# A change to a kernel

A Trainium2 kernel in Tile for eight cores. Each change is traced through the code before it is run; then its result is given, and at the end why.

## The inputs

From the reference program:

~~~python
kernel_name = 'mk_seq_preln_d1_jaxref_r4_11a00e'
~~~

The reference program's inputs, by name, type and shape, before any split over the cores:

~~~text
L0_attn_x: bfloat16 [2, 2048, 1024]
L0_attn_Wq_d: bfloat16 [1024, 12]
L0_attn_bq_d: bfloat16 [12]
L0_attn_W_qk: bfloat16 [12, 128]
L0_attn_b_qk: bfloat16 [128]
L0_attn_Wkv_d: bfloat16 [1024, 4]
L0_attn_bkv_d: bfloat16 [4]
L0_attn_Wv_u: bfloat16 [4, 1024]
L0_attn_bv_u: bfloat16 [1024]
L0_attn_Wo: bfloat16 [1024, 1024]
L0_attn_bo: bfloat16 [1024]
L0_ffn_lora_A: bfloat16 [8, 16, 1024]
L0_ffn_lora_B: bfloat16 [8, 1024, 16]
L0_ffn_W: bfloat16 [1024, 1024]
L0_ffn_bias: bfloat16 [1024]
L0_ffn_lora_weights: bfloat16 [8]
~~~

## The kernel

This version passes the check below. Lines that stand in the diff are not repeated here, as marked.

~~~python
from contextlib import ExitStack
import numpy as np
import ml_dtypes
import concourse.bass as bass
from concourse import mybir
F32 = mybir.dt.float32
BF = mybir.dt.bfloat16
I16 = mybir.dt.int16
I32 = mybir.dt.int32
AF = mybir.ActivationFunctionType
OP = mybir.AluOpType
AX = mybir.AxisListType
ALPHA, GAMMA, FIT = 0.50390625, 0.25, 0.7535041
SAFE_SCORE = 70.0
ALL = [list(range(8))]
CORES = ("core_a", "core_b", "hbm")
bf = ml_dtypes.bfloat16
def input_shard_spec():
    return {
        "L0_attn_x": ("core_a", ("core_b", "hbm"), None),
        "L0_ffn_W": (None, CORES),
        "L0_ffn_lora_A": (None, None, CORES),
# ... lines 23 to 29 stand in the diff
        for l in range(4):
            selk[1 + l, 32 * j + l] = 0.5 if j < 3 else 64.0
        selk[0, 32 * j + 4] = 1.0 if j < 3 else 184.0
    selk[0, 96 + 5] = 16256.0
    selk[0, 96 + 6] = 0.6640625
    selk[0, 96 + 7] = shift
# ... lines 36 to 41 stand in the diff
    f[96:100, 0] = 1.0 / np.log(2.0)
# ... lines 43 to 60 stand in the diff
        ps = es.enter_context(tc.tile_pool(name="ps", bufs=1, space=bass.MemoryType.PSUM))
        es.enter_context(tc.manual_schedule())
        def bank(tag, dt=F32, n=1, bufs=1):
            w = 512 * n * (1 if dt == F32 else 2)
            return ps.tile([128, w], dt, tag=tag, bufs=bufs, name="ps" + tag)
        def psA(dt=F32):
            return bank("A", dt, 2, 2)
        def psD(dt=F32):
            return bank("D", dt, 1, 2)
        def psV(dt=F32):
            return bank("V", dt)
        def psE(dt=F32):
            return bank("E", dt)
# ... lines 74 to 212 stand in the diff
        with tc.collective(replica_groups=ALL, shared_outs=[knall[:]], sems=1) as cc:
# ... lines 214 to 280 stand in the diff
        weff = cp.tile([128, 8, 1024], BF, name="weff")
        wcomb = cp.tile([128, 1024], BF, name="wcomb")
        brow = cp.tile([1, 1024], BF, name="brow")
        hold = {}
        def w_bt():
            coef = cp.tile([128, 1], F32, name="coef")
            POOL.tensor_scalar(coef[:], coefb[:], 2.0, None, OP.mult)
            POOL.tensor_scalar(a_s[:], a_sb[:], coef[:], None, OP.mult)
            p = psE(BF)
            for c in range(8):
                PE.transpose(p[:, c * 128 : (c + 1) * 128], b2[:, c, :, :].rearrange("p n r -> p (n r)"), ident)
            DVE.tensor_copy(bt[:].rearrange("k (p c) -> k c p", c=8), p[:].rearrange("k (c p) -> k c p", c=8))
        def w_eff(h):
            p = psE()
            for q in range(4):
                PE.matmul(p[:, q * 128 : (q + 1) * 128], w_sb[:, h * 4 + q, :], ident, start=(q == 0), stop=False,
                          skip_group_check=True)
            PE.matmul(p[:], a_s[:], bt[:, h * 512 : (h + 1) * 512], start=False, stop=True, skip_group_check=True)
            DVE.tensor_copy(wsh[:, h * 512 : (h + 1) * 512], p[:])
        def w_gather():
            with tc.collective(replica_groups=ALL, shared_outs=[weff[:]], sems=1) as cc:
                (recv,) = cc.sems
                cc.remote_dma_broadcast_einops(weff[:], wsh[:], remote_sem=recv, repeat="R p f -> S p R f")
                cc.wait_inc(recv, 16, acquire=[weff[:]])
        def w_vb():
            p = psE(BF)
            for c in range(8):
                PE.transpose(p[:, c * 4 : c * 4 + 4], wv_sb[:, c * 128 : (c + 1) * 128], ident[0:4, 0:4])
            wvt = cp.tile([128, 8, 4], BF, name="wvt")
            DVE.tensor_copy(wvt[:], p[:, 0:32].rearrange("p (c l) -> p c l", c=8))
            for a in range(2):
                w4 = wvb[:, 528 * a : 528 * a + 640].rearrange("p (j s) -> p j s", s=160)
                for h in range(4):
                    POOL.tensor_scalar(w4[:, :, h * 4 : h * 4 + 4], wvt[:, a * 4 : a * 4 + 4, :], maskb[:, h : h + 1],
                                       None, OP.mult)
        def w_comb(h, q):
            if q == 0:
                hold["p"] = psE()
            p = hold["p"]
            for c in range(q * 2, q * 2 + 2):
                PE.matmul(p[:], wvb[:, c * 128 : (c + 1) * 128], wo_sb[:, c, h * 512 : (h + 1) * 512],
                          start=(c == 0), stop=(c == 7))
            if q == 3:
                DVE.tensor_copy(wcomb[:, h * 512 : (h + 1) * 512], p[:])
        def w_brow(h, q):
            if q == 0:
                hold["p"] = psE()
            p = hold["p"]
            for c in range(q * 2, q * 2 + 2):
                PE.matmul(p[0:1, :], bv_sb[:, c : c + 1], wo_sb[:, c, h * 512 : (h + 1) * 512],
                          start=(c == 0), stop=(c == 7))
# ... lines 332 to 404 stand in the diff
        cur = {}
        def scores(m):
            tt, s = m // 24, m % 24
            A = psA()
            units = [((2 * s + u) // 3, (2 * s + u) % 3) for u in range(2)]
            for u, (kc, j) in enumerate(units):
                PE.matmul(A[:, u * 512 : (u + 1) * 512], kf[32 * j : 32 * j + 32, kc * 128 : (kc + 1) * 128],
                          qf[32 * j : 32 * j + 32, tt, :], start=True, stop=True)
            for kc in range(16):
                if dstep(tt, kc) == s:
                    D = psD()
                    PE.matmul(D[:], kf[96:128, kc * 128 : (kc + 1) * 128], qf[96:128, tt, :], start=True, stop=True)
                    if kc % 2 == 0:
                        cur["u"] = wk.tile([128, 2, 512], I16, name="u", tag="u", bufs=3)
                    DVE.tensor_scalar(cur["u"][:, kc % 2, :], D[:], 0.0, None, OP.max)
                    if kc % 2 == 1:
                        expd(tt, kc // 2)
            P = wk.tile([128, 1024], BF, name="P", tag="P", bufs=13)
            ACT.activation(P[:], A[:], AF.Exp)
            Ps[m] = (P, units)
        def dstep(tt, kc):
            return kc * 3 // 2 if tt < T - 1 else kc * 5 // 4
        def expd(tt, q):
            u = cur["u"][:].rearrange("p k f -> p (k f)")
            z = wk.tile([128, 1024], I16, name="z", tag="z", bufs=3)
            e = wk.tile([128, 1024], I16, name="e", tag="e", bufs=6)
            d = wk.tile([128, 1024], BF, name="d", tag="d", bufs=6)
            DVE.tensor_scalar(z[:], u, 127, 0x3F80, OP.bitwise_and, OP.bitwise_or)
            DVE.tensor_scalar(e[:], u, -128, None, OP.bitwise_and)
            POOL.tensor_tensor(d[:], u.bitcast(BF), z[:].bitcast(BF), OP.mult)
            Ds[tt, q] = (e, d)
        def av(m):
            tt, s = m // 24, m % 24
            if s == 0:
                V[tt] = psV()
            v = V[tt]
            q = s // 3
            e, d = Ds[tt, q]
# ... lines 443 to 458 stand in the diff
            DVE.transpose(vt[:].rearrange("p c l -> p (c l)"), V[tt][:])
            DVE.reciprocal(rec[:], vt[:, :, 4])
            DVE.tensor_tensor(ctx[:].rearrange("p t h l -> p h t l"),
# ... lines 462 to 474 stand in the diff
                if f:
                    f()
                    busy = True
            done = 0
            while queue and (queue[0][1] <= m or m >= N) and done < (1 if busy else 2):
                k, _ = queue.pop(0)
                av(k)
# ... lines 482 to 494 stand in the diff
        for f in bg:
            if f:
                f()
~~~

## The check

Each version is built for the chip and then run in the instruction-level simulator with its race detector on. The run must end, and the outputs must be finite and agree with the reference within bounds. A version can fail by a data race, a semaphore race, a deadlock, NaN or inf, wrong values, a read of memory that it has not written, or a refusal by the build. The simulator fills memory that was never written with NaN and refuses most reads of bytes that still belong to an earlier tile. Tile gives a tile its slot at its first write; tiles of one tag take their slots in the order in which the code first writes them, while other ready work may be reordered; a deadlock over slots is found when the kernel is built.

## Change 1, to the kernel above

~~~diff
--- before.py
+++ after.py
@@ -23,7 +23,7 @@
     }
 def _constants():
     shift = round(-128.0 * np.log2(FIT) * 4) / 4
-    c1 = np.zeros((128, 300), np.float32)
+    c1 = np.zeros((128, 428), np.float32)
     c1[:, 0:128] = np.eye(128)
     selk = c1[0:5, 128:256]
     for j in range(4):
@@ -36,6 +36,8 @@
     for l in range(4):
         c1[l, 256 + l] = 2.0
     c1[4, 260:288] = 1.0
+    for g in range(1, 4):
+        c1[0:13, 300 + 32 * g : 313 + 32 * g] = np.eye(13)
     c1 = c1.astype(bf)
     f = np.zeros((128, 5), np.float32)
     f[:, 0] = 1.0
@@ -43,18 +45,21 @@
     for h in range(4):
         f[32 * h : 32 * h + 32, 1 + h] = 1.0
     c1[:, 288:298] = f.view(np.uint16).view(bf)
-    wqc = np.zeros((13, 8, 4, 32), np.float32)
-    wqc[12, :, :, 5] = 1.0
-    wqc[12, :, :, 7] = 1.0
-    return c1, wqc.reshape(13, 1024).astype(bf)
+    wqc = np.zeros((128, 8, 4, 32), np.float32)
+    for g in range(1, 4):
+        wqc[32 * g + 12, :, :, 5] = 1.0
+        wqc[32 * g + 12, :, :, 7] = 1.0
+    pair = np.tile(np.eye(64, dtype=np.float32) / 1024, (2, 2))
+    return c1, wqc.reshape(128, 1024).astype(bf), pair
 def kernel(tc, ins, outs):
     nc = tc.nc
     PE, ACT, DVE, POOL = nc.tensor, nc.scalar, nc.vector, nc.gpsimd
-    c1_np, wqc_np = _constants()
+    c1_np, wqc_np, pair_np = _constants()
     c_1 = nc.inline_tensor(c1_np, name="c_1")
     c_wq = nc.inline_tensor(wqc_np, name="c_wq")
+    c_pair = nc.inline_tensor(pair_np, name="c_pair")
     x_d = ins["L0_attn_x"].rearrange("a s d -> (a s) d")
-    out_d = outs[0].rearrange("b s d -> (b s) d").rearrange("(c t p) f -> t p c f", c=8, t=4, p=128)
+    out_d = outs[0].rearrange("b s d -> (b s) d").rearrange("(c t p) (h f) -> t h p c f", c=8, t=8, p=64, h=2)
     with ExitStack() as es:
         cp = es.enter_context(tc.tile_pool(name="const", bufs=1))
         wk = es.enter_context(tc.tile_pool(name="work", bufs=2))
@@ -74,139 +79,126 @@
         ACT.preload_act_table_set("natural_log_exp_and_others")
         bsel = nc.tensor.partition_id() // 4
         x_sb = [cp.tile([128, 1024], BF, name=f"x{t}") for t in range(4)]
-        c1 = cp.tile([128, 300], BF, name="c1")
+        c1 = cp.tile([128, 428], BF, name="c1")
         ident = c1[:, 0:128]
         selk = c1[0:5, 128:256]
         selv = c1[0:32, 256:288]
+        repl = c1[0:13, 300:428]
         qsc = c1[:, 288:290].bitcast(F32)
         maskb = c1[:, 290:298].bitcast(F32)
-        wd = cp.tile([128, 8, 17], BF, name="wd")
+        wd = cp.tile([128, 8, 18], BF, name="wd")
         bd = cp.tile([128, 17], BF, name="bd")
         wqk = cp.tile([13, 128], BF, name="wqk")
-        wq = cp.tile([13, 8, 4, 32], BF, name="wq")
+        wq = cp.tile([128, 8, 4, 32], BF, name="wq")
+        POOL.memset(wd[:, :, 12:13], 0.0)
+        POOL.memset(wd[:, :, 17:18], 1.0 / 1024)
+        POOL.memset(bd[:, 12:13], 1.0)
         nc.sync.dma_start(out=x_sb[0][:], in_=x_d[0:128, :])
         ACT.dma_start(out=c1[:], in_=c_1[:, :])
+        ACT.dma_start(out=wd[:, :, 0:12], in_=ins["L0_attn_Wq_d"].rearrange("(p c) n -> p c n", p=128))
+        ACT.dma_start(out=wd[:, :, 13:17], in_=ins["L0_attn_Wkv_d"].rearrange("(p c) n -> p c n", p=128))
         nc.sync.dma_start(out=x_sb[1][:], in_=x_d[128:256, :])
-        ACT.dma_start(out=wd[:, :, 0:12], in_=ins["L0_attn_Wq_d"].rearrange("(c p) n -> p c n", p=128))
         nc.sync.dma_start(out=x_sb[2][:], in_=x_d[256:384, :])
-        ACT.dma_start(out=wd[:, :, 12:16], in_=ins["L0_attn_Wkv_d"].rearrange("(c p) n -> p c n", p=128))
         nc.sync.dma_start(out=x_sb[3][:], in_=x_d[384:512, :])
         nc.sync.dma_start(out=bd[:, 0:12], in_=ins["L0_attn_bq_d"][None, :].broadcast_to([128, 12]))
         nc.sync.dma_start(out=bd[:, 13:17], in_=ins["L0_attn_bkv_d"][None, :].broadcast_to([128, 4]))
-        nc.sync.dma_start(out=wq[:].rearrange("k h j r -> k (h j r)"), in_=c_wq[:, :])
         nc.sync.dma_start(out=wqk[0:12, :], in_=ins["L0_attn_W_qk"][:, :])
         nc.sync.dma_start(out=wqk[12:13, :], in_=ins["L0_attn_b_qk"][None, :])
-        w_sb = cp.tile([128, 8, 128], BF, name="w_sb")
-        nc.sync.dma_start(out=w_sb[:], in_=ins["L0_ffn_W"].rearrange("(c p) d -> p c d", p=128))
-        a_sb = cp.tile([128, 128], BF, name="a_sb")
-        nc.sync.dma_start(out=a_sb[:], in_=ins["L0_ffn_lora_A"].rearrange("n r d -> (n r) d"))
-        coefb = cp.tile([128, 1], BF, name="coefb")
-        nc.sync.dma_start(out=coefb[:], in_=ins["L0_ffn_lora_weights"][:, None].broadcast_to([8, 16]))
-        b_sb = cp.tile([128, 8, 128], BF, name="b_sb")
-        nc.sync.dma_start(out=b_sb[:], in_=ins["L0_ffn_lora_B"].rearrange("n (p c) r -> p n (c r)", p=128))
-        wo_sb = wk.tile([128, 8, 1024], BF, name="wo_sb", tag="ev")
-        nc.sync.dma_start(out=wo_sb[:], in_=ins["L0_attn_Wo"].rearrange("(c p) d -> p c d", p=128))
-        wv_sb = cp.tile([4, 1024], BF, name="wv_sb")
-        nc.sync.dma_start(out=wv_sb[:], in_=ins["L0_attn_Wv_u"][:, :])
-        bv_sb = cp.tile([128, 8], BF, name="bv_sb")
-        nc.sync.dma_start(out=bv_sb[:], in_=ins["L0_attn_bv_u"].rearrange("(c p) -> p c", p=128))
-        bo_sb = cp.tile([1, 1024], BF, name="bo_sb")
-        nc.sync.dma_start(out=bo_sb[:], in_=ins["L0_attn_bo"][None, :])
-        fb = cp.tile([128, 1024], BF, name="fb")
-        nc.sync.dma_start(out=fb[:], in_=ins["L0_ffn_bias"][None, :].broadcast_to([128, 1024]))
+        nc.sync.dma_start(out=wq[:].rearrange("k h j r -> k (h j r)"), in_=c_wq[:, :])
         eps = cp.tile([128, 1], F32, name="eps")
         POOL.memset(eps[:], 1e-5)
         onesd = cp.tile([128, 128], BF, name="onesd")
         POOL.memset(onesd[:], 1.0 / 1024)
-        POOL.memset(wd[:, :, 16:17], 1.0 / 1024)
+        wdc = cp.tile([128, 8, 18], BF, name="wdc")
+        POOL.memset(wdc[:, :, 17:18], 1.0 / 1024)
+        cb = cp.tile([128, 4, 128], BF, name="cb")
+        POOL.memset(cb[:], 0.0)
         ones = cp.tile([128, 128], BF, name="ones")
         POOL.memset(ones[:], 1.0)
-        cb = cp.tile([128, 4, 17], BF, name="cb")
-        POOL.memset(cb[:, :, 12:13], 1.0)
-        wvb = cp.tile([128, 1168], BF, name="wvb")
-        POOL.memset(wvb[:], 0.0)
         ss = cp.tile([128, 4], F32, name="ss")
         junk = cp.tile([128, 1024], BF, name="junk")
-        xT = [wk.tile([128, 8, 128], BF, name="xT", tag=("x1T" if t < 2 else "x1c")) for t in range(4)]
+        xT = [wk.tile([128, 8, 128], BF, name="xT", tag="P", bufs=13) for t in range(4)]
         pm = psE()
-        wdc = cp.tile([128, 8, 17], BF, name="wdc")
         cps = psV()
+        def down(t):
+            for c in range(8):
+                PE.matmul(cps[:, t * 32 : t * 32 + 18], xT[t][:, c, :], wdc[:, c, :], start=(c == 0), stop=(c == 7))
         for t in range(4):
             tr = (psD, psD, psA, psA)[t](BF)
+            xv = x_sb[t][:].rearrange("p (k c) -> p c k", c=8)
             for c in range(8):
-                PE.transpose(tr[:, c * 128 : (c + 1) * 128], x_sb[t][:, c * 128 : (c + 1) * 128], ident)
+                PE.transpose(tr[:, c * 128 : (c + 1) * 128], xv[:, c, :], ident)
             if t == 0:
                 for c in range(8):
-                    PE.matmul(pm[:, 0:17], onesd[:], wd[:, c, :], start=(c == 0), stop=(c == 7))
+                    PE.matmul(pm[:, 0:17], onesd[:], wd[:, c, 0:17], start=(c == 0), stop=(c == 7))
             ACT.activation(junk[:], x_sb[t][:], AF.Square, accum_out=ss[:, t : t + 1])
             DVE.tensor_copy(xT[t][:].rearrange("p c t -> p (c t)"), tr[:, 0:1024])
             if t == 0:
-                DVE.tensor_tensor(wdc[:, :, 0:16], wd[:, :, 0:16],
-                                  pm[:, None, 0:16].broadcast_to([128, 8, 16]), OP.subtract)
-                POOL.tensor_copy(wdc[:, :, 16:17], wd[:, :, 16:17])
+                DVE.tensor_tensor(wdc[:, :, 0:17], wd[:, :, 0:17],
+                                  pm[:, None, 0:17].broadcast_to([128, 8, 17]), OP.subtract)
+            if t == 2:
+                PE.matmul(pm[:, 128:256], repl, wqk[:], start=True, stop=True, skip_group_check=True)
+                for a in range(2):
+                    DVE.tensor_copy(wq[:, a * 4 : a * 4 + 4, :, 0:4],
+                                    pm[:, 128:256].rearrange("k (a j b l) -> k a b j l", a=2, j=4, b=4)[:, a])
             if t >= 1:
-                for s in ([0, 1] if t == 1 else [t]):
-                    for c in range(8):
-                        PE.matmul(cps[:, s * 32 : s * 32 + 17], xT[s][:, c, :], wdc[:, c, :],
-                                  start=(c == 0), stop=(c == 7))
-        for a in range(2):
-            POOL.tensor_copy(wq[:, a * 4 : a * 4 + 4, :, 0:4],
-                             wqk[:].rearrange("k (a j b l) -> k a b j l", a=2, j=4, b=4)[:, a])
+                down(t - 1)
+        down(3)
         wsq = cp.tile([13, 128], BF, name="wsq")
         POOL.tensor_tensor(wsq[:], wqk[:], wqk[:], OP.mult)
         cv = cps[:, 0:128].rearrange("p (t n) -> p t n", t=4)
+        mm = cp.tile([128, 4], F32, name="mm")
         mu = cp.tile([128, 4], F32, name="mu")
-        DVE.tensor_copy(mu[:], cv[:, :, 16])
-        m2 = cp.tile([128, 4], F32, name="m2")
-        DVE.tensor_tensor(m2[:], mu[:], mu[:], OP.mult)
         var = cp.tile([128, 4], F32, name="var")
-        DVE.scalar_tensor_tensor(var[:], ss[:], 1.0 / 1024, m2[:], OP.mult, OP.subtract)
         r1 = cp.tile([128, 4], F32, name="r1")
+        cf = cp.tile([128, 4, 17], F32, name="cf")
+        DVE.tensor_copy(mu[:], cv[:, :, 17])
+        DVE.tensor_tensor(mm[:], mu[:], mu[:], OP.mult)
+        DVE.scalar_tensor_tensor(var[:], ss[:], 1.0 / 1024, mm[:], OP.mult, OP.subtract)
         ACT.activation(r1[:], var[:], AF.Ln, bias=eps[:])
         ACT.activation(r1[:], r1[:], AF.Exp, scale=-0.5)
-        cf = cp.tile([128, 4, 16], F32, name="cf")
-        DVE.tensor_tensor(cf[:], cv[:, :, 0:16], r1[:, :, None].broadcast_to([128, 4, 16]), OP.mult)
-        DVE.tensor_tensor(cb[:, :, 13:17], cf[:, :, 12:16], bd[:, None, 13:17].broadcast_to([128, 4, 4]), OP.add)
-        DVE.tensor_tensor(cb[:, :, 0:12], cf[:, :, 0:12], bd[:, None, 0:12].broadcast_to([128, 4, 12]), OP.add)
-        pk = psD(BF)
-        for t in range(4):
-            PE.transpose(pk[0:5, t * 128 : (t + 1) * 128], cb[:, t, 12:17], ident)
+        DVE.tensor_tensor(cf[:], cv[:, :, 0:17], r1[:, :, None].broadcast_to([128, 4, 17]), OP.mult)
+        DVE.tensor_tensor(cb[:, :, 0:5], cf[:, :, 12:17], bd[:, None, 12:17].broadcast_to([128, 4, 5]), OP.add)
+        DVE.tensor_tensor(cb[:, :, 32:128].rearrange("p t (g n) -> p t g n", g=3)[:, :, :, 0:13],
+                          cf[:, :, None, 0:13].broadcast_to([128, 4, 3, 13]),
+                          bd[:, None, None, 0:13].broadcast_to([128, 4, 3, 13]), OP.add)
         pq = psD(BF)
         for t in range(4):
-            PE.transpose(pq[0:13, t * 128 : (t + 1) * 128], cb[:, t, 0:13], ident)
-        km = cp.tile([5, 512], BF, name="km")
-        DVE.tensor_copy(km[:], pk[0:5, 0:512])
+            PE.transpose(pq[:, t * 128 : (t + 1) * 128], cb[:, t, :], ident)
+        cq = cp.tile([128, 512], BF, name="cq")
+        DVE.tensor_copy(cq[:], pq[:, 0:512])
         kall = cp.tile([5, 8, 512], BF, name="kall")
         with tc.collective(replica_groups=ALL, shared_outs=[kall[:]], sems=1) as cc:
             (recv,) = cc.sems
-            cc.remote_dma_broadcast_einops(kall[:], km[:], remote_sem=recv, repeat="R p f -> S p R f")
+            cc.remote_dma_broadcast_einops(kall[:], cq[0:5, :], remote_sem=recv, repeat="R p f -> S p R f")
             cc.wait_inc(recv, 16, acquire=[kall[:]])
-        cq = cp.tile([13, 512], BF, name="cq")
-        ACT.copy(cq[:], pq[0:13, 0:512])
-        sqc = cp.tile([128, 4, 17], F32, name="sqc")
-        DVE.tensor_tensor(sqc[:], cb[:], cb[:], OP.mult)
+        qf = cp.tile([128, 8, 512], BF, name="qf")
+        def q_mm(dsts):
+            for hb in range(8):
+                for g, (tt, dst) in enumerate(dsts):
+                    r = slice(32 + 32 * g, 45 + 32 * g)
+                    PE.matmul(dst[:, hb * 64 : (hb + 1) * 64], wq[r, hb, :, :].rearrange("k j r -> k (j r)"),
+                              cq[r, tt * 64 : (tt + 1) * 64], start=(hb == 0), stop=(hb == 7), skip_group_check=True)
+        qa, qb = psA(), psA()
+        qd, qd2, qe, qv_ = psD(), psD(), psE(), psV()
+        q_mm([(0, qa[:, 0:512]), (1, qa[:, 512:1024]), (4, qd)])
+        ACT.activation(qf[:, 0:2, :].rearrange("p a f -> p (a f)"), qa[:], AF.Copy, scale=qsc)
+        DVE.tensor_scalar(qf[:, 4, :], qd[:], qsc, None, OP.mult)
+        sqc = cp.tile([128, 4, 45], F32, name="sqc")
         nr = cp.tile([128, 2, 4], F32, name="nr")
-        DVE.tensor_reduce(nr[:, 0, :], sqc[:, :, 0:13], AX.X, OP.add)
-        DVE.tensor_reduce(nr[:, 1, :], sqc[:, :, 13:17], AX.X, OP.add)
         nrm = cp.tile([128, 2], BF, name="nrm")
+        DVE.tensor_tensor(sqc[:], cb[:, :, 0:45], cb[:, :, 0:45], OP.mult)
+        DVE.tensor_reduce(nr[:, 0, :], sqc[:, :, 32:45], AX.X, OP.add)
+        DVE.tensor_reduce(nr[:, 1, :], sqc[:, :, 1:5], AX.X, OP.add)
         DVE.tensor_reduce(nrm[:], nr[:], AX.X, OP.max)
-        pn = psE()
-        PE.matmul(pn[0:1, 0:128], ones[0:13, 0:1], wsq[:], start=True, stop=True)
+        q_mm([(2, qb[:, 0:512]), (3, qb[:, 512:1024]), (5, qd2)])
+        PE.matmul(qe[0:1, 0:128], ones[0:13, 0:1], wsq[:], start=True, stop=True)
         for s in range(2):
-            PE.matmul(pn[0:1, 128 + s * 128 : 256 + s * 128], nrm[:, s : s + 1], ident, start=True, stop=True)
-        qf = cp.tile([128, 8, 512], BF, name="qf")
-        def q_mm(tt, dst):
-            for hb in range(8):
-                PE.matmul(dst[:, hb * 64 : (hb + 1) * 64], wq[:, hb, :, :].rearrange("k j r -> k (j r)"),
-                          cq[:, tt * 64 : (tt + 1) * 64], start=(hb == 0), stop=(hb == 7), skip_group_check=True)
-        for g in range(2):
-            pa = psA()
-            q_mm(2 * g, pa[:, 0:512])
-            q_mm(2 * g + 1, pa[:, 512:1024])
-            ACT.activation(qf[:, 2 * g : 2 * g + 2, :].rearrange("p a f -> p (a f)"), pa[:], AF.Copy, scale=qsc)
+            PE.matmul(qe[0:1, 128 + s * 128 : 256 + s * 128], nrm[:, s : s + 1], ident, start=True, stop=True)
+        ACT.activation(qf[:, 2:4, :].rearrange("p a f -> p (a f)"), qb[:], AF.Copy, scale=qsc)
         sm = cp.tile([1, 8], F32, name="sm")
         wn = cp.tile([1, 32], F32, name="wn")
-        DVE.tensor_reduce(sm[:, 0:2], pn[0:1, 128:384].rearrange("p (s f) -> p s f", s=2), AX.X, OP.max)
+        DVE.tensor_reduce(sm[:, 0:2], qe[0:1, 128:384].rearrange("p (s f) -> p s f", s=2), AX.X, OP.max)
         kn = cp.tile([1, 2], BF, name="kn")
         DVE.tensor_copy(kn[:], sm[:, 1:2].broadcast_to([1, 2]))
         knall = cp.tile([1, 8, 2], BF, name="knall")
@@ -214,67 +206,86 @@
             (recv2,) = cc.sems
             cc.remote_dma_broadcast_einops(knall[:], kn[:], remote_sem=recv2, repeat="R p f -> S p R f")
             cc.wait_inc(recv2, 16, acquire=[knall[:]])
-        DVE.tensor_reduce(wn[:], pn[0:1, 0:128].rearrange("p (h l) -> p h l", l=4), AX.X, OP.add)
+        DVE.tensor_reduce(wn[:], qe[0:1, 0:128].rearrange("p (h l) -> p h l", l=4), AX.X, OP.add)
         DVE.tensor_reduce(sm[:, 2:3], wn[:], AX.X, OP.max)
         DVE.tensor_tensor(sm[:, 3:4], sm[:, 2:3], sm[:, 0:1], OP.mult)
+        DVE.tensor_scalar(qf[:, 5, :], qd2[:], qsc, None, OP.mult)
         kf = cp.tile([128, 2048], BF, name="kf")
-        for g in range(2):
-            pa = psA()
-            for s in range(2):
-                PE.matmul(pa[:, s * 512 : (s + 1) * 512], selk, kall[:, bass.ds(bsel * 4 + 2 * g + s, 1), :],
-                          start=True, stop=True)
-            if g == 0:
-                ACT.copy(kf[:, 0:1024], pa[:])
+        ka, kb = psA(), psA()
+        for g in range(4):
+            dst = (ka, kb)[g // 2][:, (g % 2) * 512 : (g % 2) * 512 + 512]
+            PE.matmul(dst, selk, kall[:, bass.ds(bsel * 4 + g, 1), :], start=True, stop=True)
+            if g % 2 == 0:
+                ACT.copy(kf[:, g * 512 : (g + 1) * 512], dst)
             else:
-                DVE.tensor_copy(kf[:, 1024:2048], pa[:])
+                DVE.tensor_copy(kf[:, g * 512 : (g + 1) * 512], dst)
+        qe2 = psE()
+        q_mm([(6, qe2), (7, qv_)])
+        DVE.tensor_scalar(qf[:, 6, :], qe2[:], qsc, None, OP.mult)
+        ACT.activation(qf[:, 7, :], qv_[:], AF.Copy, scale=qsc)
         flag = cp.tile([1, 1], I32, name="flag")
         DVE.tensor_reduce(sm[:, 4:5], knall[:].rearrange("p r f -> p (r f)"), AX.X, OP.max)
         DVE.tensor_scalar(flag[:], sm[:, 4:5], sm[:, 3:4], 4.0 * SAFE_SCORE * SAFE_SCORE, OP.mult, OP.is_gt)
-        def q_rest(tt):
-            pd = psD()
-            q_mm(tt, pd)
-            DVE.tensor_scalar(qf[:, tt, :], pd[:], qsc, None, OP.mult)
-        for tt in range(4, 8):
-            q_rest(tt)
+        need = nc.values_load(flag[:], min_val=0, max_val=1)
+        with tc.If(need):
+            qall = qf[:].rearrange("p a f -> p (a f)")
+            with tc.For_i(0, 64) as i:
+                qs = wk.tile([128, 64], BF, name="qs")
+                DVE.tensor_copy(qs[:], qall[:, bass.ds(i * 64, 64)])
+                mx = wk.tile([64, 4, 4], F32, name="mx")
+                for j in range(4):
+                    rows = slice(32 * j, 32 * j + 4)
+                    for g in range(2):
+                        pa = psA()
+                        for s in range(2):
+                            PE.matmul(pa[0:64, s * 512 : (s + 1) * 512], qs[rows, :],
+                                      kf[rows, (2 * g + s) * 512 : (2 * g + s + 1) * 512], start=True, stop=True)
+                        DVE.tensor_reduce(mx[:, j, g : g + 1], pa[0:64, :], AX.X, OP.max)
+                    DVE.tensor_tensor(mx[:, j, 2:3], mx[:, j, 0:1], mx[:, j, 1:2], OP.max)
+                z4 = wk.tile([64, 128], BF, name="z4")
+                DVE.memset(z4[:], 0.0)
+                DVE.tensor_scalar(z4[:, 4:128:32], mx[:, :, 2], -1.0, None, OP.mult)
+                DVE.tensor_scalar(z4[:, 100:101], mx[:, 3, 2:3], -np.log(2.0) / 128, None, OP.mult)
+                DVE.tensor_copy(z4[:, 102:103], z4[:, 100:101])
+                pd = psD()
+                PE.matmul(pd[:, 0:64], z4[:], ident[0:64, 0:64], start=True, stop=True)
+                DVE.tensor_tensor(qall[:, bass.ds(i * 64, 64)], qs[:], pd[:, 0:64], OP.add)
         v_act = cp.tile([128, 16, 32], BF, name="v_act")
         v_al = cp.tile([128, 16, 32], BF, name="v_al")
         v_ga = cp.tile([128, 16, 32], BF, name="v_ga")
-        pv = psE()
-        for c in range(16):
-            PE.matmul(pv[:, c * 32 : (c + 1) * 32], kf[0:32, c * 128 : (c + 1) * 128], selv,
-                      start=(c == 0), stop=(c == 15), skip_group_check=True)
-        DVE.tensor_copy(v_act[:].rearrange("p c l -> p (c l)"), pv[:])
-        DVE.tensor_scalar(v_al[:], v_act[:], ALPHA, None, OP.mult)
-        DVE.tensor_scalar(v_ga[:], v_act[:], GAMMA, None, OP.mult)
-        need = nc.values_load(flag[:], min_val=0, max_val=1)
-        with tc.If(need):
-            qv = qf[:].rearrange("p a (h s) -> p a h s", h=8)
-            for t in range(4):
-                mx = wk.tile([128, 4, 8], F32, name="mx")
-                for j in range(4):
-                    for hb in range(8):
-                        part = wk.tile([128, 2], F32, name="part")
-                        qs = wk.tile([128, 128], BF, name="qs")
-                        rows = slice(32 * j, 32 * j + 4)
-                        DVE.tensor_copy(qs[rows, :].rearrange("p (a s) -> p a s", a=2), qv[rows, 2 * t : 2 * t + 2, hb, :])
-                        for g in range(2):
-                            pa = psA()
-                            for s in range(2):
-                                PE.matmul(pa[:, s * 512 : (s + 1) * 512], qs[rows, :],
-                                          kf[rows, (2 * g + s) * 512 : (2 * g + s + 1) * 512], start=True, stop=True)
-                            DVE.tensor_reduce(part[:, g : g + 1], pa[:], AX.X, OP.max)
-                        DVE.tensor_reduce(mx[:, j, hb : hb + 1], part[:], AX.X, OP.max)
-                z4 = wk.tile([128, 8, 128], BF, name="z4")
-                POOL.memset(z4[:], 0.0)
-                for j in range(4):
-                    DVE.tensor_scalar(z4[:, :, 32 * j + 4], mx[:, j, :], -1.0 if j < 3 else -np.log(2.0) / 128, None,
-                                      OP.mult)
-                DVE.tensor_copy(z4[:, :, 102], z4[:, :, 100])
-                for hb in range(8):
-                    pd = psD()
-                    PE.matmul(pd[:, 0:128], z4[:, hb, :], ident, start=True, stop=True)
-                    DVE.tensor_tensor(qv[:, 2 * t : 2 * t + 2, hb, :], qv[:, 2 * t : 2 * t + 2, hb, :],
-                                      pd[:, 0:128].rearrange("p (a s) -> p a s", a=2), OP.add)
+        def v_feat():
+            pv = psE()
+            for c in range(16):
+                PE.matmul(pv[:, c * 32 : (c + 1) * 32], kf[0:32, c * 128 : (c + 1) * 128], selv,
+                          start=(c == 0), stop=(c == 15), skip_group_check=True)
+            DVE.tensor_copy(v_act[:].rearrange("p c l -> p (c l)"), pv[:])
+            DVE.tensor_scalar(v_al[:], v_act[:], ALPHA, None, OP.mult)
+            DVE.tensor_scalar(v_ga[:], v_act[:], GAMMA, None, OP.mult)
+        w_sb = cp.tile([128, 8, 128], BF, name="w_sb")
+        a_sb = cp.tile([128, 128], BF, name="a_sb")
+        coefb = cp.tile([128, 1], BF, name="coefb")
+        b_sb = cp.tile([128, 8, 128], BF, name="b_sb")
+        wo_sb = cp.tile([128, 8, 1024], BF, name="wo_sb")
+        wv_sb = cp.tile([4, 1024], BF, name="wv_sb")
+        bv_sb = cp.tile([128, 8], BF, name="bv_sb")
+        bo_sb = cp.tile([1, 1024], BF, name="bo_sb")
+        fb = cp.tile([128, 512], BF, name="fb")
+        x2 = cp.tile([128, 8, 512], BF, name="x2")
+        pair = cp.tile([128, 128], F32, name="pair")
+        POOL.tensor_copy(w_sb[0:1, 0, 0:1], knall[0:1, 0, 0:1])
+        nc.sync.dma_start(out=w_sb[:], in_=ins["L0_ffn_W"].rearrange("(c p) d -> p c d", p=128))
+        nc.sync.dma_start(out=a_sb[:], in_=ins["L0_ffn_lora_A"].rearrange("n r d -> (n r) d"))
+        nc.sync.dma_start(out=coefb[:], in_=ins["L0_ffn_lora_weights"][:, None].broadcast_to([8, 16]))
+        nc.sync.dma_start(out=b_sb[:], in_=ins["L0_ffn_lora_B"].rearrange("n (p c) r -> p n (c r)", p=128))
+        nc.sync.dma_start(out=wv_sb[:], in_=ins["L0_attn_Wv_u"][:, :])
+        nc.sync.dma_start(out=wo_sb[:], in_=ins["L0_attn_Wo"].rearrange("(c p) d -> p c d", p=128))
+        nc.sync.dma_start(out=bv_sb[:], in_=ins["L0_attn_bv_u"].rearrange("(c p) -> p c", p=128))
+        nc.sync.dma_start(out=bo_sb[:], in_=ins["L0_attn_bo"][None, :])
+        nc.sync.dma_start(out=pair[:], in_=c_pair[:, :])
+        nc.sync.dma_start(out=fb[:], in_=ins["L0_ffn_bias"].rearrange("(h f) -> h f", h=2)[:, None, :].broadcast_to([2, 64, 512]))
+        x_h = x_d.rearrange("(t p) (h f) -> h p t f", p=64, h=2)
+        for h in range(2):
+            nc.sync.dma_start(out=x2[h * 64 : h * 64 + 64], in_=x_h[h])
         bt = cp.tile([128, 1024], BF, name="bt")
         a_s = cp.tile([128, 128], BF, name="a_s")
         wsh = cp.tile([128, 1024], BF, name="wsh")
@@ -332,73 +343,75 @@
             if q == 3:
                 DVE.tensor_tensor(brow[:, h * 512 : (h + 1) * 512], p[0:1, :], bo_sb[:, h * 512 : (h + 1) * 512], OP.add)
         b2 = cp.tile([128, 8, 8, 16], BF, name="b2")
-        POOL.tensor_copy(b2[:].rearrange("p c n r -> p n c r"), b_sb[:].rearrange("p n (c r) -> p n c r", c=8))
-        bg = [None] * 4 + [w_bt, None, lambda: w_eff(0), lambda: w_eff(1), w_gather, w_vb, None, None]
+        wvb = cp.tile([128, 1168], BF, name="wvb")
+        def w_pre():
+            POOL.memset(wvb[:], 0.0)
+            POOL.tensor_copy(b2[:].rearrange("p c n r -> p n c r"), b_sb[:].rearrange("p n (c r) -> p n c r", c=8))
+        bg = [None, v_feat] + [None] * 8 + [w_pre] + [None] * 3 + [w_bt] + [None] * 3 + [lambda: w_eff(0), None, None]
+        bg += [lambda: w_eff(1), None, None, w_gather, w_vb, None, None, None]
         for f in (w_comb, w_brow):
             for h in range(2):
                 for q in range(4):
                     bg.append(lambda f=f, h=h, q=q: f(h, q))
-        evs = {}
-        ctxTs = {}
-        def epilogue(t, p0, p1):
-            n = p1 - p0
-            r = slice(p0, p1)
-            x1 = wk.tile([128, 1024], BF, name="x1")
-            x1c = wk.tile([128, 1024], BF, name="x1c", tag="x1c")
-            xb = wk.tile([128, 1024], BF, name="xb")
-            ms = wk.tile([128, 2], F32, name="ms")
-            x1T = wk.tile([128, 8, 128], BF, name="x1T", tag="x1T")
-            st = wk.tile([128, 8], F32, name="st")
-            osb = wk.tile([128, 1024], BF, name="osb")
+                bg += [None, None]
+        def epilogue(t, ctxT):
+            x1 = wk.tile([128, 512], BF, name="x1")
+            x1c = wk.tile([128, 512], BF, name="x1c")
+            xb = wk.tile([128, 512], BF, name="xb")
+            x1T = wk.tile([128, 4, 128], BF, name="x1T")
+            st = wk.tile([128, 4], F32, name="st")
+            osb = wk.tile([128, 512], BF, name="osb")
             gj = wk.tile([128, 128], F32, name="gj")
-            ctxT = ctxTs[t]
-            def e3(h):
-                sl = slice(h * 512, (h + 1) * 512)
+            def e3():
                 p = psE()
-                PE.matmul(p[r, :], ctxT[:, r], wcomb[:, sl], start=True, stop=False)
-                PE.matmul(p[r, :], ones[0:1, 0:n], brow[:, sl], start=False, stop=True)
-                DVE.scalar_tensor_tensor(x1[r, sl], p[r, :], 1.0, x_sb[t][r, sl], OP.mult, OP.add,
-                                         accum_out=ms[r, h : h + 1])
-                POOL.tensor_tensor(xb[r, sl], x1[r, sl], fb[r, sl], OP.add)
+                for h in range(2):
+                    PE.matmul(p[h * 64 : h * 64 + 64, :], ctxT[:], wcomb[:, h * 512 : (h + 1) * 512],
+                              start=True, stop=False, skip_group_check=True)
+                for h in range(2):
+                    PE.matmul(p[h * 64 : h * 64 + 64, :], ones[0:1, 0:64], brow[:, h * 512 : (h + 1) * 512],
+                              start=False, stop=True, skip_group_check=True)
+                DVE.scalar_tensor_tensor(x1[:], p[:], 1.0, x2[:, t, :], OP.mult, OP.add, accum_out=st[:, 0:1])
+                POOL.tensor_tensor(xb[:], x1[:], fb[:], OP.add)
             def e4():
-                DVE.tensor_scalar(st[r, 0:1], ms[r, 0:1], ms[r, 1:2], 1.0 / 1024, OP.add, OP.mult)
-                DVE.tensor_scalar(x1c[r, :], x1[r, :], st[r, 0:1], None, OP.subtract)
+                p = psE()
+                PE.matmul(p[:, 0:1], pair[:], st[:, 0:1], start=True, stop=True)
+                DVE.tensor_scalar(x1c[:], x1[:], p[:, 0:1], None, OP.subtract)
             def e4b():
                 p = psE(BF)
-                for c in range(8):
-                    PE.transpose(p[:, c * 128 : c * 128 + n], x1c[r, c * 128 : (c + 1) * 128], ident[r, r])
-                DVE.tensor_copy(x1T[:, :, 0:n], p[:].rearrange("p (c t) -> p c t", c=8)[:, :, 0:n])
+                for c in range(4):
+                    PE.transpose(p[:, c * 128 : (c + 1) * 128], x1c[:, c * 128 : (c + 1) * 128], ident)
+                DVE.tensor_copy(x1T[:].rearrange("p c t -> p (c t)"), p[:, 0:512])
             def e5():
                 p = psE()
-                for c in range(8):
-                    PE.matmul(p[r, 0:n], x1T[:, c, 0:n], x1T[:, c, 0:n], start=(c == 0), stop=(c == 7))
-                DVE.tensor_tensor_reduce(gj[r, 0:n], p[r, 0:n], ident[r, r], 1.0 / 1024, 0.0, OP.mult, OP.add,
-                                         st[r, 3:4])
-                ACT.activation(st[r, 5:6], st[r, 3:4], AF.Ln, bias=eps[r, :])
-                ACT.activation(st[r, 6:7], st[r, 5:6], AF.Exp, scale=-0.5)
-            def e7(h, q):
-                sl = slice(h * 512, (h + 1) * 512)
+                for c in range(4):
+                    PE.matmul(p[:, 0:128], x1T[:, c, :], x1T[:, c, :], start=(c == 0), stop=(c == 3))
+                DVE.tensor_tensor_reduce(gj[:], p[:, 0:128], ident, 1.0, 0.0, OP.mult, OP.add, st[:, 1:2])
+            def e6():
+                p = psE()
+                PE.matmul(p[:, 0:1], pair[:], st[:, 1:2], start=True, stop=True)
+                ACT.activation(st[:, 2:3], p[:, 0:1], AF.Ln, bias=eps[:])
+                ACT.activation(st[:, 3:4], st[:, 2:3], AF.Exp, scale=-0.5)
+            def e7(q):
                 if q == 0:
                     hold["f"] = psE()
                 p = hold["f"]
                 for c in range(q * 2, q * 2 + 2):
-                    PE.matmul(p[r, :], x1T[:, c, 0:n], weff[:, c, sl], start=(c == 0), stop=(c == 7))
+                    for h in range(2):
+                        PE.matmul(p[h * 64 : h * 64 + 64, :], x1T[:, c % 4, (c // 4) * 64 : (c // 4) * 64 + 64],
+                                  weff[:, c, h * 512 : (h + 1) * 512], start=(c == 0), stop=(c == 7),
+                                  skip_group_check=True)
                 if q == 3:
-                    DVE.scalar_tensor_tensor(osb[r, sl], p[r, :], st[r, 6:7], xb[r, sl], OP.mult, OP.add)
+                    DVE.scalar_tensor_tensor(osb[:], p[:], st[:, 3:4], xb[:], OP.mult, OP.add)
             def e8():
-                if p0 == 0:
-                    evs[t] = wk.tile([128, 8, 1024], BF, name="ev", tag="ev")
-                ev = evs[t]
-                with tc.collective(replica_groups=ALL, shared_outs=[ev[r]], sems=1) as cc:
+                ev = wk.tile([128, 8, 512], BF, name="ev", bufs=3)
+                with tc.collective(replica_groups=ALL, shared_outs=[ev[:]], sems=1) as cc:
                     (recv,) = cc.sems
-                    cc.remote_dma_broadcast_einops(ev[r], osb[r, :], remote_sem=recv, repeat="R p f -> S p R f")
-                    cc.wait_inc(recv, 16, acquire=[ev[r]])
-                nc.sync.dma_start(out=out_d[t][r], in_=ev[r])
-            steps = [lambda: e3(0), None, lambda: e3(1), None, e4, None, e4b, None, e5]
-            for h in range(2):
-                for q in range(4):
-                    steps.append(lambda h=h, q=q: e7(h, q))
-            return steps + [None, e8]
+                    cc.remote_dma_broadcast_einops(ev[:], osb[:], remote_sem=recv, repeat="R p f -> S p R f")
+                    cc.wait_inc(recv, 16, acquire=[ev[:]])
+                for h in range(2):
+                    nc.sync.dma_start(out=out_d[t, h], in_=ev[h * 64 : h * 64 + 64])
+            return [None, None, e3, None, e4, None, e4b, None, e5, None, e6] + [
+                lambda q=q: e7(q) for q in range(4)] + [None, e8]
         LAG = 9
         T = 8
         Ps, Ds, V = {}, {}, {}
@@ -443,16 +456,14 @@
             work = []
             for h, x, w in ((0, e, v_al), (0, d, v_ga), (1, e, v_al), (1, d, v_ga)):
                 work.append((3, w[:, 2 * q + h, :], x[:].bitcast(BF)[:, h * 512 : (h + 1) * 512]))
-            dv = (work[0:1], work[1:3], work[3:4])[s % 3]
+            dv = ([], work[0:2], work[2:4])[s % 3]
             P, units = Ps.pop(m)
             mm = dv[0:1] + [(j, v_act[:, kc, :], P[:, u * 512 : (u + 1) * 512]) for u, (kc, j) in enumerate(units)]
             for j, w, x in mm + dv[1:]:
                 PE.matmul(v[32 * j : 32 * j + 32, :], w, x, start=(tt, j) not in cur, stop=False, skip_group_check=True)
                 cur[tt, j] = 1
         def finish(tt):
-            t, half = tt // 2, tt % 2
-            if half == 0:
-                ctxTs[t] = wk.tile([128, 128], BF, name="ctxT")
+            ctxT = wk.tile([128, 64], BF, name="ctxT")
             vt = wk.tile([128, 16, 32], F32, name="vt")
             rec = wk.tile([128, 16], F32, name="rec")
             ctx = wk.tile([128, 2, 8, 4], BF, name="ctx")
@@ -462,13 +473,14 @@
                               vt[:].rearrange("p (h t) l -> p h t l", t=2)[:, :, :, 0:4],
                               rec[:].rearrange("p (h t) -> p h t", t=2)[:, :, :, None].broadcast_to([128, 8, 2, 4]),
                               OP.mult)
-            DVE.transpose(ctxTs[t][:, half * 64 : half * 64 + 64], ctx[:].rearrange("p t h l -> p (t h l)"))
+            DVE.transpose(ctxT[:], ctx[:].rearrange("p t h l -> p (t h l)"))
+            return ctxT
         N = 24 * T
         queue = []
         for m in range(N + 40):
             if m < N:
                 scores(m)
-                queue.append((m, m + LAG + (2 if m % 24 == 0 and m else 0)))
+                queue.append((m, m + LAG + (2 if m % 24 == 0 and m else 0) - max(0, (m - N + 24) // 4)))
             busy = False
             if bg and m >= 1:
                 f = bg.pop(0)
@@ -482,13 +494,7 @@
                 done += 1
                 if k % 24 == 23:
                     tt = k // 24
-                    finish(tt)
-                    if tt == 6:
-                        bg += epilogue(3, 0, 64)
-                    elif tt == 7:
-                        bg += epilogue(3, 64, 128)
-                    elif tt % 2 == 1:
-                        bg += epilogue(tt // 2, 0, 128)
+                    bg += epilogue(tt, finish(tt))
                     break
             if m >= N and not queue:
                 break
~~~

### Trace

1. Hunks, in order.
 - Constants: `c1` grows to 428 columns with three shifted 13-row identities. `wqc` becomes 128 rows, and `pair` (fp32 [128,128]) is new. `out_d` is cut t=8, p=64, h=2.
 - Prologue: `wd`/`wdc` get 18 columns and row order `(p c)`. `cb` is [128,4,128], `xT` moves to tag "P", and the repl matmul writes `pm[:, 128:256]`. One transposed `cq` feeds both the K gather and Q.
 - Q: `q_mm` uses row groups 32/64/96 into banks of A, D, E and V.
 - Safe path: rewritten as `tc.For_i(0, 64)`.
 - Late loads: `wo_sb` goes to const; `x2` and `pair` are new; `fb` is halved.
 - `bg` is spread with Nones. The epilogue runs per `tt` on 64 tokens by two halves. `ev` is [128,8,512] with bufs=3, and `ctxT` is [128,64] per `tt`.
 - `dv` is split 0/2/2, and the lag shrinks at the end.

2. Feature order. `wd` row p*8+c sits at partition p, chunk c. `xv = ..."p (k c) -> p c k"` picks column k*8+c, which the transpose puts on partition k. The two agree.
 Column 12: `POOL.memset(wd[:, :, 12:13], 0.0)` gives mean 0, so `wdc` is 0 there and `cf` is 0. `POOL.memset(bd[:, 12:13], 1.0)` then yields the constant 1. Column 17 of `wdc` is 1/1024, so `cv[:, :, 17]` is the mean. Every `wdc` column has a writer (0:17 by DVE, 17 by POOL).

3. `cb`: columns 0:5 are [1, kv], the row order `selk` expects (row 0 constant). Columns 32+32g..+13 are q and the 1, and the rest is the memset zero. After the transposes, `cq[0:5]` is the old `km`, and rows 32g+i are q. Norms read 32:45 and 1:5 of `sqc`, which match.

4. `wq`: `repl` is K=13, M=128, so `pm` row 32g+i equals `wqk[i]`. The copy shape is [128,4,4,4] on both sides and touches only 0:4. The ones at 5 and 7 come from the DMA, row 32g+12. `pm[:, 128:256]` with start clears the bank's bits after the 0:17 group has ended; the Trainium skill's PSUM page says data survives such a clear, and nothing accumulates there afterwards.

5. Do row tiles collide in `q_mm`? The skill warns that different row tiles must not write one bank together. Call 1: rows 32→A0 half 0, 64→A0 half 1, 96→D. Call 2: the other A buffer's two banks and the other D. Call 3: 32→E, 64→V. Each row group has a bank of its own within a call.
 Slots: tr0, tr1, pq, qd, qd2 take D slots 0,1,0,1,0. `ka` waits for the ACT read of `qa`, `kb` for that of `qb`, and both reads precede the kf copies on ACT. PE's `qe` work needs `nrm`, which needs `qd` read on DVE, which needs only call 1. `qd2` waits for the DVE copy of `pq`, already queued. No cycle.

6. Safe path: 64 blocks of 64 columns make 4096 = 8*512. Each block is wholly written into `qs`, and `mx` columns 0..2 are written before being read. `z4` columns 4, 36, 68, 100 are set, then 100 is rewritten and 102 copied, matching the old scales. The matmul is K=64, M=128, N=64. The step argument of `For_i` is omitted; whether it has a default is not printed, so nothing rests on it.

7. Space, in bytes with 32-byte rounding. Const: the prologue through `cq` is 17344, `kall`+`qf` reach 33728, through `v_ga` 41952, through `wo_sb` 62720, through `pair` 76576, through `brow` 101408, and with coef, wvt, b2, wvb 105888. Work: P, u, z, e, d 63488; five [128,512]-sized epilogue tags 10240; st and gj 1088; ev 24576; qs, mx, z4 896; ctxT, vt, rec, ctx 4736; total 105024. The sum is 210912 against about 208 KiB. It fits by about 1,900. The old kernel by the same sum is 209056.

8. Does `ctxT` with two slots deadlock? finish(2) needs the slot that e3 of epilogue 0 reads. `bg` starts with 2+8+1+3+1+3+3 = 21 entries, then 8 gives 29, then 16*3 gives 77. Index i is popped at m=i+1. Epilogue 0 starts at index 77 and its e3 is index 79, popped at m=80. finish(2) follows av(71), ready at 71+9=80 at the earliest. Within a step `bg.pop(0)` comes before the `av(k)` loop, so e3 is emitted first; a backlog only makes finish later. The margin is one position in one step, but it holds. Epilogue 1: e3 at m=97, finish(3) no sooner than 104. Later ones have more room (131 against 152).

9. P slots: worst case after m=24 (ready 35), where tiles 24..35 are live, 12 of 13. xT's four are long released when m=9 reuses one. e/d with 6: in the last tile expd runs at s = 1,3,6,8,11,13,16,18. The seventh needs q=0 released; av s=2 runs by about s=13. The eighth needs q=1, whose av s=5 runs by s=16. Both precede the writes. The shortened lag gives at least 4 steps, and Ds for s=21 exists from s=18.

10. `dv` = ([], 0:2, 2:4) covers all four items once; `dv[0:1]` of [] is []. The first write to each quadrant still carries start. `v_feat` is at m=2, before the first av at m=9.

11. Epilogue. e3: start per h clears only its own quadrants (0-1, 2-3), and the brow matmuls then accumulate. `x2` partition h*64+p, slot t is token t*64+p, half h; `fb` is laid the same way, its [2,64,512] source having the destination's element count, as `coefb`'s [8,16] source does. `pair` adds the two halves over 1024 in fp32, a dtype the matmul takes. The PSUM pointer scalar in e4 is beside an SBUF tensor, so the one-PSUM-tensor rule is kept. e5's diagonal is the half sum of squares, and e6 sums and scales once. e7: chunk c uses `c % 4` and token columns (c//4)*64, so feature c*128+k meets `weff[:, c]`. The E bank is held from q=0 to q=3 with only Nones between in `bg`.
 `out_d[t, h]` is [64,8,512], equal to `ev`'s half.

12. Late loads: the POOL write of `w_sb[0:1,0,0:1]` precedes its DMA on overlapping bytes, which Tile orders. wvb's memset in `w_pre` (m=11) precedes `w_vb`; b2 precedes `w_bt` (m=15).

13. Weighing: the riskiest new access is finish(2)'s write of `ctxT`, closed by `f = bg.pop(0)` standing before `av(k)` at m=80. Second is space, about 1,900 bytes inside the limit. No fault follows from the printed lines; the forecast is a pass, with leftover doubt on the loop call and the tight space.

Verdict before the run: it passes the check (chance of passing: 77 in 100).

### Result

The version passed the check.

## Why change 1 passed

A near version read memory that it had not written, or went out of bounds:

~~~text
concourse.bass_interp.WorkerFailure: Worker process crashed during simulation: 1 (exit code 1), 2 (exit code 1), 3 (exit code 1), 4 (exit code 1), 5 (exit code 1), 6 (exit code 1), 7 (exit code 1), 8 (exit code 1)
Worker 1 raised ValueError: wqk_115: access pattern [[4096, 3], [1, 1536]] at element offset 4096, with 2-byte elements, spans bytes [0, 3072) of each partition, counted from the tensor's first byte there, but the tensor's bytes there are [0, 256). On trn2 a run past the end does not wrap into the next partition: it lands on whatever is allocated after the tensor in the same one. Keep the access inside the tensor, or allocate one tensor that covers the whole range
[cut]
~~~

From that version to this one (the hunks that bear on the fault; one other is left out):

~~~diff
--- before.py
+++ after.py
@@ -24,5 +24,5 @@
 def _constants():
     shift = round(-128.0 * np.log2(FIT) * 4) / 4
-    c1 = np.zeros((128, 300), np.float32)
+    c1 = np.zeros((128, 428), np.float32)
     c1[:, 0:128] = np.eye(128)
     selk = c1[0:5, 128:256]
@@ -37,4 +37,6 @@
         c1[l, 256 + l] = 2.0
     c1[4, 260:288] = 1.0
+    for g in range(1, 4):
+        c1[0:13, 300 + 32 * g : 313 + 32 * g] = np.eye(13)
     c1 = c1.astype(bf)
     f = np.zeros((128, 5), np.float32)
@@ -78,18 +80,18 @@
         bsel = nc.tensor.partition_id() // 4
         x_sb = [cp.tile([128, 1024], BF, name=f"x{t}") for t in range(4)]
-        c1 = cp.tile([128, 300], BF, name="c1")
+        c1 = cp.tile([128, 428], BF, name="c1")
         ident = c1[:, 0:128]
         selk = c1[0:5, 128:256]
         selv = c1[0:32, 256:288]
+        repl = c1[0:13, 300:428]
         qsc = c1[:, 288:290].bitcast(F32)
         maskb = c1[:, 290:298].bitcast(F32)
         wd = cp.tile([128, 8, 18], BF, name="wd")
         bd = cp.tile([128, 17], BF, name="bd")
-        wqk = cp.tile([128, 128], BF, name="wqk")
+        wqk = cp.tile([13, 128], BF, name="wqk")
         wq = cp.tile([128, 8, 4, 32], BF, name="wq")
         POOL.memset(wd[:, :, 12:13], 0.0)
         POOL.memset(wd[:, :, 17:18], 1.0 / 1024)
         POOL.memset(bd[:, 12:13], 1.0)
-        POOL.memset(wqk[:], 0.0)
         nc.sync.dma_start(out=x_sb[0][:], in_=x_d[0:128, :])
         ACT.dma_start(out=c1[:], in_=c_1[:, :])
@@ -101,7 +103,6 @@
         nc.sync.dma_start(out=bd[:, 0:12], in_=ins["L0_attn_bq_d"][None, :].broadcast_to([128, 12]))
         nc.sync.dma_start(out=bd[:, 13:17], in_=ins["L0_attn_bkv_d"][None, :].broadcast_to([128, 4]))
-        wqk_g = wqk[32:128, :].rearrange("(g k) n -> g k n", k=32)
-        nc.sync.dma_start(out=wqk_g[:, 0:12, :], in_=ins["L0_attn_W_qk"][None, :, :].broadcast_to([3, 12, 128]))
-        nc.sync.dma_start(out=wqk_g[:, 12, :], in_=ins["L0_attn_b_qk"][None, :].broadcast_to([3, 128]))
+        nc.sync.dma_start(out=wqk[0:12, :], in_=ins["L0_attn_W_qk"][:, :])
+        nc.sync.dma_start(out=wqk[12:13, :], in_=ins["L0_attn_b_qk"][None, :])
         nc.sync.dma_start(out=wq[:].rearrange("k h j r -> k (h j r)"), in_=c_wq[:, :])
         eps = cp.tile([128, 1], F32, name="eps")
@@ -136,11 +137,13 @@
                 DVE.tensor_tensor(wdc[:, :, 0:17], wd[:, :, 0:17],
                                   pm[:, None, 0:17].broadcast_to([128, 8, 17]), OP.subtract)
+            if t == 2:
+                PE.matmul(pm[:, 128:256], repl, wqk[:], start=True, stop=True, skip_group_check=True)
+                for a in range(2):
+                    DVE.tensor_copy(wq[:, a * 4 : a * 4 + 4, :, 0:4],
+                                    pm[:, 128:256].rearrange("k (a j b l) -> k a b j l", a=2, j=4, b=4)[:, a])
             if t >= 1:
                 down(t - 1)
         down(3)
-        for a in range(2):
-            POOL.tensor_copy(wq[:, a * 4 : a * 4 + 4, :, 0:4],
-                             wqk[:].rearrange("k (a j b l) -> k a b j l", a=2, j=4, b=4)[:, a])
-        wsq = cp.tile([128, 128], BF, name="wsq")
+        wsq = cp.tile([13, 128], BF, name="wsq")
         POOL.tensor_tensor(wsq[:], wqk[:], wqk[:], OP.mult)
         cv = cps[:, 0:128].rearrange("p (t n) -> p t n", t=4)
~~~

The weakest place is getting the 13 rows of `W_qk` and `b_qk` onto partitions 32, 64 and 96, where `q_mm` reads them. This version loads one copy inside the tile, with `nc.sync.dma_start(out=wqk[0:12, :]` and `out=wqk[12:13, :]`, and lets TensorE copy it: `PE.matmul(pm[:, 128:256], repl, wqk[:], ...)`. The identities in `c1[0:13, 300 + 32 * g : 313 + 32 * g]` make `pm` row 32g+i equal `wqk` row i.

The near version wrote the replicas by DMA through `wqk[32:128, :].rearrange("(g k) n -> g k n", k=32)`, destination `wqk_g[:, 0:12, :]`. Group g is dim 0, and k steps whole partitions in a later dim. The message shows it: `[[4096, 3], [1, 1536]]` at offset 4096 is 3 groups 32 rows apart from row 32, with 12 × 128 elements run together. That is 3072 bytes in one partition, against the 256 the row holds.

The deciding rule, that an SBUF-side DMA takes partitions from dim 0 only and never wraps, is on the Trainium skill's DMA page; its SBUF page says the same of compute engines, and the message states the part about not wrapping. They agree. On a chip the near version would overwrite neighbouring tiles (not run).

The trace in hindsight. The forecast was right. Step 4 decided it: it derives that `pm` row 32g+i equals `wqk[i]`, the replacement for the faulty DMA. It never tested the `wqk` loads as a bounds risk, and step 13 named `ctxT` as the riskiest access instead.

Step 8 miscounts. `bg += [None, None]` stands in the body of `for h`, outside `for q`, so two Nones follow each group of four pieces. That is 16 + 4*2 = 24 entries after the 29, so 53 stand ahead of epilogue 0, not 77. Its e3 is index 55, popped at m=56, and that of epilogue 1 is popped at m=73. finish(2), at m=80 at the earliest, therefore has 24 steps to spare, not one position, and the access that step 13 calls the riskiest was never close. The conclusion of step 8, no deadlock, stands.

Step 11 is also false in "with only Nones between in `bg`". The four `e7` entries come from one comprehension and are adjacent, with nothing between them; the Nones follow each group of four `w_comb` or `w_brow` pieces. Its conclusion stands.

Recounted and holding: 210912 bytes against about 208 KiB, and 209056 for the old kernel.

The pass settles two doubts for the build: it accepts `tc.For_i(0, 64)` without the step argument, which step 6 left open, and the tiles fit. Whether a run entered that arm is not shown.

To carry over. When a change replicates rows onto several partition groups, write out each SBUF-side DMA pattern and check that only dim 0 steps partitions; a later dim that does runs on inside one partition's row, past the tile.
